# A change to a kernel

A Trainium2 kernel in Tile. Each change is traced through the code before it is run; then its result is given, and at the end why.

## The inputs

From the reference program:

~~~python
kernel_name = 'mk_gps_d1_gnn_r16_cd2c35'
~~~

The reference program's inputs, by name, type and shape:

~~~text
x: float32 [625, 1024]
src: int32 [20000]
dst: int32 [20000]
L0_gnn_W_self0: float32 [1024, 1024]
L0_gnn_W_neigh0: float32 [1024, 1024]
L0_gnn_b0: float32 [1024]
L0_gnn_W_self1: float32 [1024, 1024]
L0_gnn_W_neigh1: float32 [1024, 1024]
L0_gnn_b1: float32 [1024]
L0_mix_Wq: float32 [1024, 1024]
L0_mix_Wk: float32 [1024, 1024]
L0_mix_Wv: float32 [1024, 1024]
L0_mix_Wo: float32 [1024, 1024]
L0_mix_bo: float32 [1024]
L0_ffn_router_w: float32 [1024, 8]
L0_ffn_w1: float32 [8, 1024, 1024]
L0_ffn_w2: float32 [8, 1024, 1024]
L0_ffn_shared_gate_up: float32 [1024, 2048]
L0_ffn_shared_down: float32 [1024, 1024]
L0_ffn_shared_gate_w: float32 [1024, 1]
~~~

## The kernel

This version passes the check below. Parts that the changes do not touch are left out, as marked.

~~~python
from contextlib import ExitStack
import concourse.bass as bass
import concourse.tile as tile
from concourse import mybir
from concourse.bass import ds
from concourse._compat import with_exitstack
from concourse.masks import make_identity
F32 = mybir.dt.float32
F32R = mybir.dt.float32r
F16 = mybir.dt.float16
BF16 = mybir.dt.bfloat16
I32 = mybir.dt.int32
U32 = mybir.dt.uint32
AF = mybir.ActivationFunctionType
ALU = mybir.AluOpType
AX = mybir.AxisListType
N = 625
T = 128
NT = -(-N // T)
NP = N + 1
D = 1024
KT = D // 128
XP = NT * T
E = 20000
NG = 10
ET = 125
CH = E // (ET * NG)
EP = E // (2 * ET)
WIN = 128
SPAN = NP + WIN
BITS = 5
HW = 313
RING = 40
NE = 8
CAPS = (224, 224, 224, 160, 160, 160, 128, 128)
WIDE = 6
REG = sum(CAPS)
OVB = 8
ROWS = REG + OVB * 128
SPARE = NT * T - N
ALL = ROWS + -(-2 * SPARE // 32) * 32
TURNED = [(half, 2 * g + u) for g in range(2) for half in range(2) for u in range(2)]
RANKS = (0, 1, 2, 6, 3, 4, 5, 7)
WARM = 20
MORE = 3
PARTS = ((0, 314), (314, 312))
EPS = 1e-5
MAGIC = 1.5 * 2.0 ** 23
def rows(t):
    return slice(0, min(T, N - t * T))
def cols(t):
    return slice(t * T, min((t + 1) * T, N))
def pieces(t):
    n = min(T, N - t * T)
    m = n // 16 * 16
    return [(slice(t * T + a, t * T + b), slice(a, b)) for a, b in ((0, m), (m, n)) if b > a]
@with_exitstack
def gps_layer(ctx: ExitStack, tc: tile.TileContext, x, src, dst,
# ... lines 59 to 61 left out
    const = ctx.enter_context(tc.tile_pool(name="const", bufs=1))
    big = ctx.enter_context(tc.tile_pool(name="big", bufs=6))
    wts = ctx.enter_context(tc.tile_pool(name="wts", bufs=3))
    tmp = ctx.enter_context(tc.tile_pool(name="tmp", bufs=5))
    small = ctx.enter_context(tc.tile_pool(name="small", bufs=4))
    psum = ctx.enter_context(tc.tile_pool(name="psum", bufs=8, space=bass.MemoryType.PSUM))
    dram = ctx.enter_context(tc.tile_pool(name="dram", bufs=1, space=bass.MemoryType.DRAM))
    def slot_t(name, dt=F32R):
        t = big.tile([128, KT, XP], dt, name=name, tag="big")
        return t
    def slot_n(name, dt=F32):
        t = big.tile([128, NT, D], dt, name=name, tag="big")
        return t
    def bank(name="ps"):
        return psum.tile([128, 512], F32, name=name, tag="ps")
    def split(srcap, hi, lo, eng=None, order=lambda ins: ins):
        return (order(nc.scalar.copy(hi, srcap)), order((eng or nc.vector).tensor_sub(lo, srcap, hi.bitcast(F32))))
    class Stream:
        def __init__(self, ahead, pair=None):
            self.pair, self.one, self.ready = pair, None, []
            self.todo, self.loaded, self.ahead, self.raw = [], 0, ahead, {}
            self.used = 0
            self.stop, self.more = None, None
        def add(self, ap):
            self.todo.append(ap)
        def load(self, upto):
            while self.loaded < min(upto, len(self.todo), self.stop or upto):
                ap = self.todo[self.loaded]
                if callable(ap):
                    ap = self.todo[self.loaded] = ap()
                if self.one is not None:
                    r = self.one
                elif self.more is not None and self.loaded % 2:
                    r = self.more.tile([128, D], F32, name="wmore", tag="wmore", bufs=MORE)
                else:
                    r = wts.tile([128, D], F32, name="wraw", tag="wraw")
                v = r.rearrange("p (a b) -> p a b", b=ap.shape[2])
                dma = nc.sync.dma_start(v, ap)
                if self.loaded < 3:
                    tc.keep_in_program_order(dma)
                self.raw[self.loaded] = r
                self.loaded += 1
        def next(self, eng=None, **order):
            if self.ready:
                return self.ready.pop(0)
            i = self.used
            self.used += 1
            self.load(max(i + self.ahead, i + 1))
            ap = self.todo[i]
            r = self.raw.pop(i)
            if self.pair is not None:
                hi, lo = self.pair[:, i % 2, 0, :], self.pair[:, i % 2, 1, :]
            else:
                hi = wts.tile([128, D], F32R, name="whi", tag="whi")
                lo = wts.tile([128, D], F32R, name="wlo", tag="wlo")
            split(r, hi, lo, eng, **order)
            b = ap.shape[2]
            return (hi.rearrange("p (a b) -> p a b", b=b), lo.rearrange("p (a b) -> p a b", b=b))
    st = Stream(3)
    def cols_ap(w, o):
        return w.rearrange("(k p) n -> p k n", p=128)[:, :, o * 128:(o + 1) * 128]
    def rows_ap(w, half, u):
        return w.rearrange("(k p) n -> p k n", p=128)[:, 2 * u:2 * u + 2, half * 512:(half + 1) * 512]
    def row_aps(w):
        return [rows_ap(w, half, u) for half in range(2) for u in range(4)]
    def pair_aps(w):
        v = w.rearrange("(k p) n -> p k n", p=128)
        return [v[:, 4 * g:4 * g + 4, q * 256:(q + 1) * 256] for q in range(4) for g in range(2)]
    def add_ws(w, base=0):
        for o in range(KT):
            st.add(cols_ap(w, base + o))
    def add_ts(w):
        for ap in row_aps(w):
            st.add(ap)
    add_ws(wk)
    add_ws(ws0)
    add_ts(wq)
    add_ts(wv)
    add_ts(wo)
    add_ts(wn0)
    add_ts(wn1)
    add_ts(ws1)
    for o in range(KT):
        st.add(cols_ap(sgu, o))
        st.add(cols_ap(sgu, KT + o))
    def turned_aps(w):
        return [rows_ap(w, half, u) for half, u in TURNED]
    turns, turn_v = None, {}
    def ranked(w, aps, r, i):
        if r not in turn_v:
            turn_v[r] = nc.sync.value_load(turns[0:1, r:r + 1], min_val=0, max_val=NE - 1)
        return aps(w[ds(turn_v[r], 1)].rearrange("e k n -> (e k) n"))[i]
    for r in RANKS:
        for w, aps in ((w1, pair_aps), (w2, row_aps)) if r < WIDE else ((w1, row_aps), (w2, turned_aps)):
            for i in range(8):
                st.add(lambda w=w, aps=aps, r=r, i=i: ranked(w, aps, r, i))
    st.stop = len(st.todo)
    add_ts(sdown)
    def ts_half(xh, xl, accs, first=True, last=True, step=None):
        for u in range(4):
            wh, wl = st.next()
            for t in range(NT):
                c, acc = cols(t), accs[t][rows(t), :]
                for k in range(2):
                    kt = 2 * u + k
                    f = first and kt == 0
                    s = last and kt == KT - 1
                    nc.tensor.matmul(acc, xh[:, kt, c], wh[:, k, :], start=f, stop=False)
                    nc.tensor.matmul(acc, xh[:, kt, c], wl[:, k, :], start=False, stop=False)
                    nc.tensor.matmul(acc, xl[:, kt, c], wh[:, k, :], start=False, stop=s)
            if step:
                step(u)
    def ws_tile(xh, xl, accs, parts, last=True, w=None, step=None):
        wh, wl = w or st.next()
        for kt in range(KT):
            for (c0, n), ps in zip(parts, accs):
                c = slice(c0, c0 + n)
                s = last and kt == KT - 1
                nc.tensor.matmul(ps[:, :n], wh[:, kt, :], xh[:, kt, c], start=kt == 0, stop=False)
                nc.tensor.matmul(ps[:, :n], wh[:, kt, :], xl[:, kt, c], start=False, stop=False)
                nc.tensor.matmul(ps[:, :n], wl[:, kt, :], xh[:, kt, c], start=False, stop=s)
            if step:
                step()
    at_ctx = ExitStack()
    atp = at_ctx.enter_context(tc.tile_pool(name="atp", bufs=1))
    edge_ctx = ExitStack()
    edgep = edge_ctx.enter_context(tc.tile_pool(name="edgep", bufs=1))
    warm = const.tile([1, 1], F32, name="warm")
    nc.vector.memset(warm, 1.0)
    nc.scalar.activation(warm, warm, AF.Sqrt)
    ident = const.tile([128, 128], F32, name="ident")
    make_identity(nc, ident)
    iota = edgep.tile([128, HW], F16, name="iota")
    nc.gpsimd.iota(iota, pattern=[[1, HW]], base=0, channel_multiplier=0,
                   allow_small_or_imprecise_dtypes=True)
    cold = edgep.tile([128, 512], BF16, name="cold")
# ... lines 198 to 201 left out
    mid = edgep.tile([128, 1], F32, name="mid")
    nc.gpsimd.memset(mid, MAGIC)
    def stats(xt, mv, half=None, order=None):
        st6 = half if half is not None else small.tile([128, 2, 6], F32, name="bnst")
        for h in range(2):
            if half is None:
                order(nc.vector.bn_stats(st6[:mv.shape[0], h, :], xt[:, h * 512:(h + 1) * 512]))
        (order or (lambda ins: ins))(nc.vector.bn_aggr(mv, st6[:mv.shape[0]]))
    def inv_std(var, y, z, a, order=lambda ins: ins):
        order(nc.vector.tensor_scalar(a, var, EPS, None, op0=ALU.add))
        order(nc.scalar.activation(y, a, AF.Sqrt))
        order(nc.vector.reciprocal(y, y))
        order(nc.vector.tensor_mul(z, y, y))
        order(nc.vector.tensor_mul(z, z, a))
        order(nc.vector.tensor_scalar(z, z, -0.5, 1.5, op0=ALU.mult, op1=ALU.add))
        order(nc.vector.tensor_mul(y, y, z))
    def normalise(eng, yt, xt, mean, y, z):
        if eng is nc.vector:
            nc.vector.tensor_scalar(yt, xt, mean, y, op0=ALU.subtract, op1=ALU.mult)
        else:
            nc.vector.scalar_tensor_tensor(z, mean, -1.0, y, op0=ALU.mult, op1=ALU.mult)
            nc.scalar.activation(yt, xt, AF.Identity, bias=z, scale=y)
    def by_k(nat):
        return nat.rearrange("p (c k) -> p k c", k=KT)
    def to_t(nat, t, hi, lo, order=None, both={}):
        for g in range(2):
            ps = bank("pst").rearrange("p (a b) -> p a b", b=128)
            for k in range(4):
                kt = 4 * g + k
                tr = nc.tensor.transpose(ps[:, k, rows(t)], nat[:, kt], ident[rows(t), rows(t)])
                if order:
                    order(tr)
            done = split(ps[:, :, rows(t)], hi[:, 4 * g:4 * g + 4, cols(t)], lo[:, 4 * g:4 * g + 4, cols(t)],
                         **both)
        return done
    def pad(*tiles):
        for t in tiles:
            nc.vector.memset(t[:, :, N:NP].bitcast(F32), 0.0)
    def recip(dsttile, a, scratch):
        nc.vector.reciprocal(dsttile, a)
        nc.vector.scalar_tensor_tensor(scratch, dsttile, -1.0, a, op0=ALU.mult, op1=ALU.mult)
        nc.vector.tensor_scalar(scratch, scratch, 2.0, None, op0=ALU.add)
        nc.vector.tensor_mul(dsttile, dsttile, scratch)
    xnh, xnl = slot_t("xnh"), slot_t("xnl")
    pad(xnh, xnl)
    ei = edgep.tile([EP, 2, 2 * ET], I32, name="ei")
    xts = big.tile([128, NT, D], F32, name="xts", tag="big")
    keep = tc.keep_in_program_order
    def load_x(t):
        for r, p in pieces(t):
            keep(nc.sync.dma_start(xts[p, t, :], x[r, :]))
# ... lines 253 to 259 left out
    lnv = const.tile([128, NT, 2], F32, name="lnv")
    nc.vector.memset(lnv, 1.0)
    lnt = const.tile([128, 3, NT], F32, name="lnt")
    def first_stats(t):
        stats(xts[rows(t), t, :], lnv[rows(t), t, :], order=keep)
    def first_scale(t):
        inv_std(lnv[:T, t:t + 1, 1], *(lnt[:T, i, t:t + 1] for i in range(3)), order=keep)
        keep(nc.vector.scalar_tensor_tensor(lnt[:T, 1, t:t + 1], lnv[:T, t:t + 1, 0], -1.0, lnt[:T, 0, t:t + 1],
                                            op0=ALU.mult, op1=ALU.mult))
    def first_norm(t):
        p = rows(t)
        keep(nc.scalar.activation(xts[p, t, :], xts[p, t, :], AF.Identity,
                                  bias=lnt[p, 1, t:t + 1], scale=lnt[p, 0, t:t + 1]))
    def first_turn(t):
        return to_t(xts[rows(t), t, :].rearrange("p (k c) -> p k c", c=128), t, xnh, xnl, keep, dict(order=keep))
    edges = edgep.tile([EP, 2, 2 * ET], F32, name="edges")
    edt = edgep.tile([128, 2, 2, NG, CH // 2], F32, name="edt")
    esrc, edst = edt[:ET, 0], edt[:ET, 1]
    first_dst = edgep.tile([128, NG], F32, name="first_dst")
    first_col = edgep.tile([1, NG], I32, name="first_col")
    def turn_edges():
        pse = bank("psed")[:, :4 * EP].rearrange("p (a b) -> p a b", b=EP)
        for i in range(4):
            nc.tensor.transpose(pse[:ET, i, :], edges[:, i // 2, (i % 2) * ET:(i % 2 + 1) * ET], ident[:EP, :EP])
        keep(nc.scalar.copy(edt[:ET].rearrange("p a h g j -> p (a h) (g j)"), pse[:ET]))
        psf = bank("psf")
        nc.tensor.transpose(psf[:, :EP], edges[:, 1, 0:1].to_broadcast([EP, 128]), ident[:EP, :EP])
        keep(nc.scalar.copy(first_dst, psf[:, :EP].rearrange("p (g j) -> p g j", g=NG)[:, :, 0]))
    shared = big.tile([128, 8 * NP], F32, name="shared", tag="big")
    kbuf = shared[:, 5 * NP:].rearrange("p (i s) -> p i s", s=NP)
    ksum = const.tile([128, KT], F32, name="ksum")
    krs = const.tile([128, KT], F32, name="krs")
    kscr = const.tile([128, KT], F32, name="kscr")
    def keys_back(o):
        ke = kbuf[:, o % 3, :N]
        for t0, n in ((0, NT - 1), (NT - 1, 1)):
            ps = bank("pskt").rearrange("p (a b) -> p a b", b=128)
            p = rows(t0)
            for t in range(n):
                nc.tensor.transpose(ps[p, t, :], ke[:, cols(t0 + t)], ident)
            nc.scalar.copy(knat[p, t0:t0 + n, o * 128:(o + 1) * 128], ps[p, :n, :])
    def keys_exp(o):
        ke = kbuf[:, o % 3, :N]
        mx = small.tile([128, 2], F32, name="mx")
        nc.vector.reduce_max(mx[:, 0:1], ke, axis=AX.X)
        nc.vector.tensor_scalar(mx[:, 1:2], mx[:, 0:1], -1.0, None, op0=ALU.mult)
        nc.scalar.activation(ke, ke, AF.Exp, bias=mx[:, 1:2], accum_out=ksum[:, o:o + 1])
# ... lines 307 to 317 left out
        wh, wl = wks[o]
        c0, n = ((0, 2 * T), (2 * T, NP - 2 * T))[i] if o < 3 else PARTS[i]
        c, ps = slice(c0, c0 + n), kps[0]
        for kt in range(4 * h, 4 * h + 4):
# ... lines 322 to 332 left out
    def keys_steps(n):
        for _ in range(n):
            k = ks[0]
            ks[0] += 1
            if 8 <= k < 4 * KT + 8 and k % 4 == 0:
                keys_exp((k - 8) // 4)
            if 12 <= k < 4 * KT + 12 and k % 4 == 0:
                keys_back((k - 12) // 4)
            if k < 8 * KT:
                keys_step(k)
    def keys_weights(o):
        wks[o] = st.next(nc.gpsimd, order=keep)
# ... lines 345 to 373 left out
    field = edgep.tile([128, 2, NG, CH // 2], F32, name="field")
    srow = edgep.tile([128, 2, NG, CH // 2], F32, name="srow")
    unit = edgep.tile([128, 2, NG, CH // 2], I32, name="unit")
# ... lines 377 to 385 left out
    hot = big.tile([128, RING, 2 * WIN], F16, name="hot", tag="big")
    packed = edgep.tile([128, SPAN], F32, name="packed")
    nc.gpsimd.memset(packed, 0.0)
    def one_hot(h, i, g):
        e = (slice(0, ET), i // 8, g, slice(i % 8, i % 8 + 1))
        nc.vector.tensor_scalar(h[:ET, :WIN], iota[:ET, :WIN], edst[e], None, op0=ALU.is_equal)
        return nc.vector.tensor_scalar(h[:ET, WIN:], iota[:ET, :WIN], srow[e], unit[e].bitcast(F32),
                                       op0=ALU.is_equal, op1=ALU.mult)
    pa, made, counted, hots = [None], [0], [0], []
    def one_hots(n):
        for _ in range(n):
            c = made[0]
            if c < NG * CH:
                made[0] += 1
                hots.append(one_hot(hot[:, c % RING, :], c % CH, c // CH))
    def count_chunks(n):
        for _ in range(n):
# ... lines 403 to 418 left out
    b0n = const.tile([KT, 128], F32, name="b0n")
    nc.gpsimd.dma_start(b0n, b0.rearrange("(k p) -> k p", p=128))
    b0t = const.tile([128, KT], F32, name="b0t")
# ... lines 422 to 427 left out
    hself = slot_t("hself", F32)
# ... lines 429 to 432 left out
    ath = atp.tile([128, NT, XP], F32R, name="ath")
    degs = const.tile([128, 5, NT], F32, name="degs")
    nc.gpsimd.memset(degs, 0.0)
    two = const.tile([128, 2], F32R, name="two")
    nc.vector.memset(two.bitcast(F32), 1.0)
    def unpack():
        for s in range(NT - 1, 0, -1):
            step = 2.0 ** (BITS * (s - 2))
            part = tmp.tile([128, NP], F32, name="part", tag="tmp")
            nc.scalar.activation(part[:T], packed[:T, :NP], AF.Identity, bias=mid[:T], scale=1.0 / step)
            nc.vector.tensor_scalar(ath[:T, s, :NP], part[:T], MAGIC, None, op0=ALU.subtract)
            nc.vector.scalar_tensor_tensor(packed[:T, :NP], ath[:T, s, :NP].bitcast(F32), -step, packed[:T, :NP],
                                           op0=ALU.mult, op1=ALU.add)
        nc.scalar.activation(ath[:T, 0, :NP], packed[:T, :NP], AF.Identity, scale=2.0 ** (2 * BITS))
        nc.vector.reduce_max(degs[:T, 4, 1:2], ath[:T, NT - 1, :NP].bitcast(F32), axis=AX.X)
    def inverse_degrees():
        nc.vector.tensor_scalar(degs[:T, 1, :], degs[:T, 0, :], 1.0, None, op0=ALU.max)
        recip(degs[:T, 2, :], degs[:T, 1, :], degs[:T, 3, :])
    def degrees():
        ps = bank("psdg")
        for t in range(NT):
            for s in range(NT):
                nc.tensor.matmul(ps[rows(t), 2 * t:2 * t + 2], ath[rows(s), s, cols(t)], two[rows(s)],
                                 start=s == 0, stop=s == NT - 1)
        for a, b in ((0, NT - 1), (NT - 1, NT)):
            nc.vector.tensor_copy(degs[rows(a), 0, a:b],
                                  ps[rows(a), 2 * a:2 * b].rearrange("p (t k) -> p t k", k=2)[:, :, 0])
        inverse_degrees()
    rare = const.tile([1, 1], I32, name="rare")
    def look():
        nc.vector.reduce_sum(degs[:T, 4, 0:1], degs[:T, 0, :], axis=AX.X)
        ps = bank("psdm").rearrange("p (a b) -> p a b", b=128)
        for k in range(2):
            nc.tensor.transpose(ps[:1, k, :T], degs[:T, 4, k:k + 1], ident[:T, :T])
        few = const.tile([1, 2], F32, name="few")
        nc.vector.reduce_sum(few[:, 0:1], ps[:1, 0, :T], axis=AX.X)
        nc.vector.reduce_max(few[:, 1:2], ps[:1, 1, :T], axis=AX.X)
        nc.vector.tensor_scalar(few[:, 0:1], few[:, 0:1], float(E), None, op0=ALU.is_lt)
        nc.vector.scalar_tensor_tensor(rare, few[:, 1:2], 16.0, few[:, 0:1], op0=ALU.is_ge, op1=ALU.add)
    ard = dram.tile([NT * WIN, NP], F32, name="ard")
    atd = dram.tile([N, NP], F32R, name="atd")
    def recount():
        acc = tmp.tile([128, NP], F32, name="acc", tag="tmp")
        sep = tmp.tile([128, 2, HW], F32, name="sep", tag="tmp")
        ct = tmp.tile([128, HW], F32, name="ct", tag="tmp")
        nc.vector.tensor_tensor(edst, edst, first_dst[:ET, None, :, None].to_broadcast([ET, 2, NG, CH // 2]), op=ALU.add)
        nc.vector.tensor_scalar(field[:ET], esrc, float(HW), None, op0=ALU.is_ge)
        nc.vector.scalar_tensor_tensor(esrc, field[:ET], -float(HW), esrc, op0=ALU.mult, op1=ALU.add)
        nc.vector.tensor_scalar(field[:ET], field[:ET], 4095.0, 1.0, op0=ALU.mult, op1=ALU.add)
        with tc.For_i(0, NT, 1) as r:
            nc.vector.memset(acc, 0.0)
            with tc.For_i(0, NG, 1) as g:
                ps = bank("pa")
                for i in range(CH):
                    h = tmp.tile([128, WIN + HW + 1], F16, name="hrare", tag="tmp")
                    nc.vector.tensor_scalar(h[:ET, :WIN], iota[:ET, :WIN], edst[:, i // 8, ds(g, 1), i % 8], None, op0=ALU.is_equal)
                    nc.vector.tensor_scalar(h[:ET, WIN:WIN + HW], iota[:ET, :HW], esrc[:, i // 8, ds(g, 1), i % 8],
                                            field[:ET, i // 8, ds(g, 1), i % 8], op0=ALU.is_equal, op1=ALU.mult)
                    nc.tensor.matmul(ps[:, :HW], h[:ET, :WIN], h[:ET, WIN:WIN + HW], start=i == 0, stop=i == CH - 1)
                nc.scalar.activation(ct, ps[:, :HW], AF.Identity, bias=mid, scale=2.0 ** -12)
                nc.vector.tensor_scalar(sep[:, 1, :], ct, MAGIC, None, op0=ALU.subtract)
                nc.vector.scalar_tensor_tensor(sep[:, 0, :], sep[:, 1, :], -4096.0, ps[:, :HW],
                                               op0=ALU.mult, op1=ALU.add)
                nc.vector.tensor_add(acc, acc, sep.rearrange("p a s -> p (a s)"))
            nc.gpsimd.dma_start(ard[ds(r * WIN, WIN), :], acc)
            nc.vector.tensor_scalar(edst, edst, float(WIN), None, op0=ALU.subtract)
        for j in range(NT):
            aj = tmp.tile([128, NP], F32, name="aj", tag="tmp")
            nc.gpsimd.dma_start(aj[rows(j)], ard[cols(j), :])
            for s in range(NT):
                ps = bank("psat")
                nc.tensor.transpose(ps[rows(s), rows(j)], aj[rows(j), cols(s)], ident[rows(j), rows(j)])
                al = tmp.tile([128, T], F32R, name="al", tag="tmp")
                split(ps[rows(s), rows(j)], ath[rows(s), s, cols(j)], al[rows(s), rows(j)])
                nc.gpsimd.dma_start(atd[cols(s), cols(j)], al[rows(s), rows(j)])
        for t in range(NT):
            pt = bank("psdt")
            for s in range(NT):
                al = tmp.tile([128, T], F32R, name="al", tag="tmp")
                nc.gpsimd.dma_start(al[rows(s), rows(t)], atd[cols(s), cols(t)])
                nc.tensor.matmul(pt[rows(t), :2], ath[rows(s), s, cols(t)], two[rows(s)], start=s == 0, stop=False)
                nc.tensor.matmul(pt[rows(t), :2], al[rows(s), rows(t)], two[rows(s)], start=False, stop=s == NT - 1)
            nc.vector.tensor_copy(degs[rows(t), 0, t:t + 1], pt[rows(t), 0:1])
        inverse_degrees()
    def low_part(s):
        al = tmp.tile([128, NP], F32R, name="al", tag="tmp")
        nc.gpsimd.dma_start(al[rows(s), :N], atd[cols(s), :N])
        nc.vector.memset(al[rows(s), N:NP].bitcast(F32), 0.0)
        return al
    def inverse(t0, n):
        ps = bank("psd").rearrange("p (a b) -> p a b", b=128)
        for t in range(n):
            p = rows(t0 + t)
            nc.tensor.transpose(ps[:, t, p], degs[p, 2, t0 + t:t0 + t + 1].to_broadcast([p.stop, 128]), ident[p, p])
        c = slice(t0 * T, min((t0 + n) * T, N))
        nc.scalar.copy(dinv[:, c], ps.rearrange("p a b -> p (a b)")[:, :c.stop - c.start])
    xsd = dram.tile([ALL, D], F32, name="xsd")
    ysd = dram.tile([ALL, D], F32, name="ysd")
    zt = const.tile([128, 256], F32, name="zt")
    zrows = [(xsd, r) for r in range(0, ROWS, 256)] + [(ysd, r) for r in range(REG, ROWS, 256)]
    zrows = [(buf, r, min(256, ROWS - r)) for buf, r in zrows]
    def fill():
        for i, (buf, r, n) in enumerate(zrows):
            if i:
                nc.gpsimd.memset(zt, 0.0)
            else:
                nc.gpsimd.tensor_scalar(zt, hself[:, 7, :256], 0.0, 0.0, op0=ALU.max, op1=ALU.min)
            nc.gpsimd.dma_start(buf[r:r + n, :].rearrange("(p a) (c d) -> p (a c) d", p=128, d=256),
                                zt[:, None, :].to_broadcast([128, n // 32, 256]))
        nc.gpsimd.dma_start(ysd[ROWS:, :].rearrange("p (c d) -> p c d", d=256),
                            zt[:ALL - ROWS, None, :].to_broadcast([ALL - ROWS, 4, 256]))
    fill()
    qt = slot_t("qt", F32)
    def queries_back(half, t, q):
        qf, p = q.rearrange("p h d -> p (h d)"), rows(t)
        pt = bank("psqt").rearrange("p (a b) -> p a b", b=128)
        for k in range(4):
            nc.tensor.transpose(pt[:, k, p], qf[p, k * 128:(k + 1) * 128], ident[p, p])
        nc.scalar.copy(qt[:, 4 * half:4 * half + 4, cols(t)], pt[:, :, p])
    def queries(half, accs):
        for t in range(NT):
            p = rows(t)
            ps = accs[t][p, :].rearrange("p (h d) -> p h d", d=64)
            q = tmp.tile([128, 8, 64], F32, name="q", tag="tmp")
            qm = small.tile([128, 3, 8], F32, name="qm")
# ... lines 558 to 565 left out
    accs = [bank("psq") for _ in range(NT)]
    ts_half(xnh, xnl, accs)
    back = iter(list(queries(0, accs)))
    def queries_step(u):
        for a in (next(back, None), next(back, None)):
            if a:
                queries_back(*a)
        if u == 0:
            degrees()
        elif u == 1:
            look()
    accs = [bank("psq") for _ in range(NT)]
    ts_half(xnh, xnl, accs, step=queries_step)
    back = iter(list(queries(1, accs)))
    mid_ctx = ExitStack()
    midp = mid_ctx.enter_context(tc.tile_pool(name="midp", bufs=1))
    dinv = midp.tile([128, NP], F32, name="dinv")
    def values_step(half, u):
        if half == 0:
            for a in (next(back, None), next(back, None)):
                if a:
                    queries_back(*a)
        elif u > 1:
            inverse(*((0, NT - 1), (NT - 1, 1))[u - 2])
    vnat = None
    for half in range(2):
        accs = [bank("psv") for _ in range(NT)]
        ts_half(xnh, xnl, accs, step=lambda u: values_step(half, u))
        vnat = vnat or slot_n("vnat")
        for t in range(NT):
            (nc.scalar.copy if t % 2 else nc.vector.tensor_copy)(
                vnat[rows(t), t, half * 512:(half + 1) * 512], accs[t][rows(t), :])
    recip(krs, ksum, kscr)
    nc.vector.tensor_scalar(krs, krs, 0.125, None, op0=ALU.mult)
    cbd = midp.tile([128, KT, 128], F32, name="cbd")
    nc.gpsimd.memset(cbd, 0.0)
    for o in range(KT):
        ps = bank("psc")
        for t in range(NT):
            c = slice(o * 128, (o + 1) * 128)
            nc.tensor.matmul(ps[:, :128], knat[rows(t), t, c], vnat[rows(t), t, c], start=t == 0, stop=t == NT - 1)
        for h in range(2):
            r = slice(h * 64, (h + 1) * 64)
            nc.vector.tensor_scalar(cbd[r, o, r], ps[r, r], krs[r, o:o + 1], None, op0=ALU.mult)
    rare_v = nc.values_load(rare[0:1, 0:1], min_val=0, max_val=2)
    with tc.If(rare_v > 0, preferred_fallthrough_block=False):
        recount()
        inverse(0, NT - 1)
        inverse(NT - 1, 1)
    aoh, aol = slot_t("aoh"), slot_t("aol")
    for o in range(KT):
        for c0, n in PARTS:
            n = min(n, N - c0)
            ps = bank("psa")
            nc.tensor.matmul(ps[:, :n], cbd[:, o, :], qt[:, o, c0:c0 + n], start=True, stop=True)
            split(ps[:, :n], aoh[:, o, c0:c0 + n], aol[:, o, c0:c0 + n])
    bsums = big.tile([128, 2, D], F32, name="bsums", tag="big")
    bsum = bsums[:, 0, :]
# ... lines 624 to 626 left out
    accd = dram.tile([N, D], F32, name="accd")
    for half in range(2):
        hs = slice(half * 512, (half + 1) * 512)
        accs = [bank("pso") for _ in range(NT)]
        ts_half(aoh, aol, accs)
        for t in range(NT):
            xr = tmp.tile([128, 512], F32, name="xr", tag="tmp")
            p = rows(t)
            for r, q in pieces(t):
                nc.gpsimd.dma_start(xr[q], x[r, hs])
            nc.gpsimd.tensor_add(xr[p], xr[p], bsum[p, hs])
            nc.vector.tensor_add(xr[p], accs[t][p, :], xr[p])
            for r, q in pieces(t):
                nc.gpsimd.dma_start(accd[r, hs], xr[q])
    def neighbours(xh, xl, gh, gl):
        for half in range(2):
            hs = slice(half * 512, (half + 1) * 512)
            accs = [bank("psg") for _ in range(NT)]
            ts_half(xh, xl, accs)
            for t in range(NT):
                split(accs[t][rows(t), :], gh[rows(t), t, hs], gl[rows(t), t, hs])
    g0h, g0l = slot_n("g0h", F32R), slot_n("g0l", F32R)
    neighbours(xnh, xnl, g0h, g0l)
    with tc.If(rare_v > 0, preferred_fallthrough_block=False):
        for s in range(NT):
            al = low_part(s)
            for o in range(KT):
                for c0, n in PARTS:
                    ps = bank("pslo")
                    c = slice(c0, min(c0 + n, N))
                    nc.tensor.matmul(ps[:, :n], g0h[rows(s), s, o * 128:(o + 1) * 128], al[rows(s), c0:c0 + n],
                                     start=True, stop=True)
                    lt = tmp.tile([128, NP], F32, name="lt", tag="tmp")
                    nc.vector.tensor_mul(lt[:, c], ps[:, :min(n, N - c0)], dinv[:, c])
                    nc.vector.tensor_add(hself[:, o, c], hself[:, o, c], lt[:, c])
    hth, htl = slot_t("hth"), slot_t("htl")
    pad(hth, htl)
    def hidden_low(o, hr):
        nc.vector.scalar_tensor_tensor(htl[:, o, :N], hr[:, :N], 0.0, hth[:, o, :N].bitcast(F32),
                                       op0=ALU.max, op1=ALU.subtract)
    hrs = None
    for group in ((0, 1, 2), (3, 4, 5), (6, 7)):
        accs = {o: [bank("psag") for _ in PARTS] for o in group}
        def part(o, s, g, a, start=False, stop=False):
            for (c0, n), ps in zip(PARTS, accs[o]):
                nc.tensor.matmul(ps[:, :n], g[rows(s), s, o * 128:(o + 1) * 128], a[rows(s), s, c0:c0 + n],
                                 start=start, stop=stop)
        for o in group:
            part(o, 0, g0h, ath, start=True)
        for o in group:
            part(o, 0, g0l, ath)
            for s in range(1, NT):
                part(o, s, g0h, ath)
                part(o, s, g0l, ath, stop=s == NT - 1)
            hr = tmp.tile([128, NP], F32, name="hr", tag="tmp")
            for (c0, n), ps in zip(PARTS, accs[o]):
                c = slice(c0, min(c0 + n, N))
                nc.vector.tensor_mul(hr[:, c], ps[:, :min(n, N - c0)], dinv[:, c])
            nc.vector.tensor_add(hr[:, :N], hr[:, :N], hself[:, o, :N])
            nc.scalar.activation(hth[:, o, :N], hr[:, :N], AF.Relu)
            if o:
                hidden_low(o - 1, hrs)
            hrs = hr
    hidden_low(KT - 1, hrs)
    g1h, g1l = slot_n("g1h", F32R), slot_n("g1l", F32R)
    neighbours(hth, htl, g1h, g1l)
    x2 = slot_n("x2")
    for half in range(2):
        hs = slice(half * 512, (half + 1) * 512)
        accs = [bank("psx") for _ in range(NT)]
        ts_half(hth, htl, accs)
        for t in range(NT):
            p = rows(t)
            for r, q in pieces(t):
                nc.gpsimd.dma_start(x2[q, t, hs], accd[r, hs])
            nc.vector.tensor_add(x2[p, t, hs], accs[t][p, :], x2[p, t, hs])
    with tc.If(rare_v > 0, preferred_fallthrough_block=False):
        for s in range(NT):
            al = low_part(s)
            for t in range(NT):
                for half in range(2):
                    hs = slice(half * 512, (half + 1) * 512)
                    ps = bank("pslo")
                    p = rows(t)
                    nc.tensor.matmul(ps[p, :], al[rows(s), cols(t)], g1h[rows(s), s, hs], start=True, stop=True)
                    nc.vector.scalar_tensor_tensor(x2[p, t, hs], ps[p, :], degs[p, 2, t:t + 1], x2[p, t, hs],
                                                   op0=ALU.mult, op1=ALU.add)
    xst = const.tile([128, NT, 2, 6], F32, name="xst")
    def turn(tiles):
        for t in tiles:
            to_t(by_k(xfn[rows(t), t, :]), t, xfh, xfl, tc.keep_in_program_order)
    def last_mean(group, before=(), after={}):
        accs = {t: [bank("psm") for _ in range(2)] for t in group}
        def mean(t, s, a, g, start=False, stop=False):
            for h in range(2):
                nc.tensor.matmul(accs[t][h][rows(t), :], a[rows(s), s, cols(t)], g[rows(s), s, h * 512:(h + 1) * 512],
                                 start=start, stop=stop)
        for t in group:
            mean(t, 0, ath, g1h, start=True)
        for t in group:
            mean(t, 0, ath, g1l)
            for s in range(1, NT):
                if (t, s) == (group[0], 2):
                    turn(before)
                mean(t, s, ath, g1h)
                mean(t, s, ath, g1l, stop=s == NT - 1)
            for h in range(2):
                p = rows(t)
                xh = x2[p, t, h * 512:(h + 1) * 512]
                nc.vector.scalar_tensor_tensor(xh, accs[t][h][p, :], degs[p, 2, t:t + 1], xh,
                                               op0=ALU.mult, op1=ALU.add)
                nc.vector.bn_stats(xst[p, t, h, :], xh)
            last_norm(t)
            turn(after.get(t, ()))
# ... lines 741 to 743 left out
    def last_norm(t):
        p = rows(t)
        stats(None, lnv[p, t, :], xst[:, t])
        y, z, a = (lnt[p, i, t:t + 1] for i in range(3))
        inv_std(lnv[p, t, 1:2], y, z, a)
        normalise(nc.scalar if t < NT - 1 else nc.vector, by_k(xfn[p, t, :]),
                  x2[p, t, :].rearrange("p (k c) -> p k c", k=KT), lnv[p, t, 0:1], y, z)
# ... lines 751 to 755 left out
    late = ctx.enter_context(tc.tile_pool(name="late", bufs=1))
    rwf = late.tile([128, KT, 10], F32, name="rwf")
# ... lines 758 to 760 left out
    rwp = late.tile([128, KT, 2, 10], F32R, name="rwp")
    rwz = late.tile([128, KT, 2, 10], F32R, name="rwz")
# ... lines 763 to 765 left out
    lgt = late.tile([20, XP], F32, name="lgt")
    nc.gpsimd.memset(lgt[:, NP:], 0.0)
    def logits():
        for c0, n in PARTS:
            ps = bank("psr")
            c = slice(c0, c0 + n)
            for kt in range(KT):
                nc.tensor.matmul(ps[:20, :n], rwp[:, kt], xfh[:, kt, c], start=kt == 0, stop=False)
                nc.tensor.matmul(ps[:20, :n], rwz[:, kt], xfl[:, kt, c], start=False, stop=kt == KT - 1)
            nc.vector.tensor_copy(lgt[:20, c], ps[:20, :n])
    SPARTS = ((0, 3 * T), (3 * T, NP - 3 * T))
    def shared_mul(o, g, u):
        for i, (c0, n) in enumerate(SPARTS):
            n = min(n, N - c0)
            sx = tmp.tile([128, 3 * T], F32, name="sgt", tag="tmp")
            nc.scalar.activation(sx[:, :n], g[i][:, :n], AF.Silu)
            nc.vector.tensor_mul(sx[:, :n], sx[:, :n], u[i][:, :n])
            split(sx[:, :n], sth[:, o, c0:c0 + n], stl[:, o, c0:c0 + n])
# ... lines 784 to 796 left out
    it8 = late.tile([128, NE], F32, name="it8")
    nc.gpsimd.iota(it8, pattern=[[1, NE]], base=0, channel_multiplier=0,
                   allow_small_or_imprecise_dtypes=True)
    onesb = late.tile([128, 128], BF16, name="onesb")
    nc.vector.memset(onesb, 1.0)
    before = late.tile([128, 128], BF16, name="before")
    jp = late.tile([128, 128], F32, name="jp")
    nc.gpsimd.iota(jp, pattern=[[1, 128]], base=0, channel_multiplier=-1,
                   allow_small_or_imprecise_dtypes=True)
    nc.vector.tensor_scalar(before, jp, 0.0, None, op0=ALU.is_gt)
    def rt(name, *shape, dt=F32):
        return late.tile([128, *shape], dt, name=name)
# ... lines 809 to 811 left out
    def after_scatters(dma):
        for name in scatters:
            tc.add_manual_dep(dma.ins, name, mybir.DependencyInfo(
                mybir.DependencyClass.Sync, mybir.DependencyReason.DATA), reason="the rows of every token")
    def expert_load(row, n):
        xb = late.tile([128, 2 * D], F32, name="xb")
        if n == 128:
            after_scatters(nc.gpsimd.dma_start(xb[:, :D], xsd[ds(row, 128), :]))
        else:
            for q in range(4):
                after_scatters(nc.gpsimd.dma_start(
                    xb[q * 32:(q + 1) * 32, :8 * n].rearrange("r (t f) -> r t f", f=256),
                    xsd[ds(row, n), q * 256:(q + 1) * 256].rearrange("(t r) f -> r t f", r=32)))
        return xb
    def expert_in(xb, n):
        if n == 128:
            xs = big.tile([128, 2, KT, 128], F32R, name="xs", tag="big")
# ... lines 829 to 833 left out
        else:
            xs = big.tile([128, KT, 2, n], F32R, name="xs", tag="big")
            for t0 in range(0, n // 32, 4):
# ... lines 837 to 839 left out
                for g in range(2):
                    k = slice(4 * g, 4 * g + 4)
                    raw = tmp.tile([128, 4, 32 * tb], F32, name="raw", tag="tmp")
# ... lines 843 to 846 left out
    def first(r):
        return sum(CAPS[:r])
# ... lines 849 to 851 left out
    for o in range(1, KT):
# ... lines 853 to 881 left out
        if o == 3:
# ... lines 883 to 949 left out
            for t in range(NT):
                for k in range(2):
# ... lines 952 to 954 left out
                    tc.declare_no_dep(sc.ins, group="scatter", reason="every slot is written once")
                    tc.add_to_no_dep_group("scatter", sc.ins)
                    scatters.append(sc.ins.name)
        ga = [bank("psga") for _ in SPARTS]
        ws_tile(xfh, xfl, ga, SPARTS)
# ... lines 960 to 963 left out
        shared_mul(o, ga, up)
    st.more, st.ahead = late, 3 + MORE
    def expert_wide(row, n, xs, between):
        rest = n - 128
        beside = rest <= 64
        he = big.tile([128, KT, 2 * n], F32R, name="he", tag="big")
        main, more = n + (rest if beside else 0), n + (0 if beside else 128)
        for q in range(KT // 2):
            ps = [bank("pse") for _ in range(2)]
            for g in range(2):
                wh, wl = st.next()
                for a in range(2):
                    for k in range(4):
                        kt = 4 * g + k
                        c = slice(a * 128, (a + 1) * 128)
                        def low():
                            nc.tensor.matmul(ps[a][:, :n], wl[:, k, c], xs[:, kt, 0, :], start=False, stop=False)
                        if kt == KT - 1:
                            low()
                        nc.tensor.matmul(ps[a][:, :2 * n], wh[:, k, c], xs[:, kt], start=kt == 0, stop=kt == KT - 1)
                        if kt < KT - 1:
                            low()
            s = tmp.tile([128, 2, n], F32, name="set", tag="tmp")
            for a in range(2):
                nc.scalar.copy(s[:, a, :], ps[a][:, n:2 * n])
                nc.vector.tensor_add(s[:, a, :], ps[a][:, :n], s[:, a, :])
            nc.scalar.activation(s, s, AF.Silu)
            h2 = he[:, 2 * q:2 * q + 2]
            if beside:
                nc.scalar.copy(h2[:, :, :n], s)
                for a0, b0, m in ((0, main, 128), (128, more, rest)):
                    nc.vector.tensor_sub(h2[:, :, b0:b0 + m], s[:, :, a0:a0 + m], h2[:, :, a0:a0 + m].bitcast(F32))
            else:
                split(s, h2[:, :, :n], h2[:, :, n:])
        r = between() if between else None
        for half in range(2):
            accs = [bank("psy") for _ in range(2)]
            for u in range(4):
                wh, wl = st.next()
                rows_product(accs[0], lambda kt, p: he[:, kt, p * main:p * main + 128], u, wh, wl)
                if beside:
                    for k in range(2):
                        kt = 2 * u + k
                        f, e = kt == 0, kt == KT - 1
                        both = (accs[1][:2 * rest], he[:, kt, 128:128 + 2 * rest], wh[:, k, :])
                        low = (accs[1][:rest], he[:, kt, 128:n], wl[:, k, :])
                        for m in (low, both) if e else (both, low):
                            nc.tensor.matmul(*m, start=f and m is both, stop=e and m is both)
                else:
                    rows_product(accs[1][:rest], lambda kt, p: he[:, kt, 128 + p * n:n + p * n], u, wh, wl)
            expert_out(row, accs[:1], half, nc.vector.tensor_copy)
            y = tmp.tile([128, 512], F32, name="y", tag="tmp")
            if beside:
                nc.scalar.copy(y[:rest], accs[1][rest:2 * rest])
                nc.vector.tensor_add(y[:rest], accs[1][:rest], y[:rest])
            else:
                nc.vector.tensor_copy(y[:rest], accs[1][:rest])
            nc.gpsimd.dma_start(ysd[ds(row + 128, rest), half * 512:(half + 1) * 512], y[:rest])
        return r
    def expert_out(row, accs, half, copy):
        for b, acc in enumerate(accs):
            y = tmp.tile([128, 512], F32, name="y", tag="tmp")
            copy(y, acc)
            nc.gpsimd.dma_start(ysd[ds(row + b * 128, 128), half * 512:(half + 1) * 512], y)
    def rows_product(acc, h, u, wh, wl):
        for k in range(2):
            kt = 2 * u + k
            nc.tensor.matmul(acc, h(kt, 0), wh[:, k, :], start=kt == 0, stop=False)
            nc.tensor.matmul(acc, h(kt, 0), wl[:, k, :], start=False, stop=False)
            nc.tensor.matmul(acc, h(kt, 1), wh[:, k, :], start=False, stop=kt == KT - 1)
    def expert_narrow(row, xs, nxt, between=None):
        he = big.tile([128, 2, KT, 128], F32R, name="he", tag="big")
        s = [None, None]
        def turn(g):
            ps = bank("psht").rearrange("p (a b) -> p a b", b=128)
            for k in range(4):
                nc.tensor.transpose(ps[:, k, :], s[g][:, k * 128:(k + 1) * 128], ident)
            split(ps, he[:, 0, 4 * g:4 * g + 4, :], he[:, 1, 4 * g:4 * g + 4, :])
        for half in range(2):
# ... lines 1043 to 1048 left out
            s[half] = tmp.tile([128, 512], F32, name="set", tag="tmp")
            nc.scalar.activation(s[half], acc, AF.Silu)
        r = between() if between else None
        accs = [bank("psy") for _ in range(2)]
        for i, (half, u) in enumerate(TURNED):
# ... lines 1054 to 1057 left out
        for half in range(2):
            expert_out(row, accs[half:half + 1], half, nc.scalar.copy)
        return r
    for i, r in enumerate(RANKS):
        between = None
        if i < NE - 1:
            n = CAPS[RANKS[i + 1]]
            xb = expert_load(first(RANKS[i + 1]), n)
            between = lambda: expert_in(xb, n)
        if r < WIDE:
            xs = expert_wide(first(r), CAPS[r], xs, between)
        else:
            xs = expert_narrow(first(r), xs, st.next, between)
    st.stop = None
    st.load(st.used + st.ahead)
    st.ready = [st.next(), st.next()]
    n_over = nc.values_load(oi[0:1, OVB:OVB + 1], min_val=0, max_val=OVB)
    with tc.If(n_over > 0):
        with tc.For_i(0, n_over, 1) as j:
            ej = nc.values_load(oi[0:1, ds(j, 1)], min_val=0, max_val=NE - 1)
            row = REG + j * 128
            ovw = big.tile([128, 2, 2, D], F32R, name="ovw", tag="big")
            ov = Stream(1, pair=ovw)
            for w, aps in ((w1, row_aps), (w2, turned_aps)):
                for a in aps(w[ds(ej, 1)].rearrange("e k n -> (e k) n")):
                    ov.add(a)
            xb = expert_load(row, 128)
            ov.one = xb[:, D:]
            expert_narrow(row, expert_in(xb, 128), ov.next)
    ys = [slot_n(f"ys{k}") for k in range(2)]
    for t in range(NT):
        for k in range(2):
# ... lines 1090 to 1092 left out
    for half in range(2):
        hs = slice(half * 512, (half + 1) * 512)
        accs = [bank("psz") for _ in range(NT)]
# ... lines 1096 to 1104 left out
_INS = ['x', 'src', 'dst', 'L0_gnn_W_self0', 'L0_gnn_W_neigh0', 'L0_gnn_b0', 'L0_gnn_W_self1',
# ... lines 1106 to 1108 left out
_OUTS = [((N, D), 'float32')]
def kernel(**inputs):
# ... lines 1111 to 1117 left out
    for name in _INS:
        a = _np.ascontiguousarray(inputs[name])
        arrays[f"in_{name}_dram"] = a
        args.append(nc.dram_tensor(f"in_{name}_dram", a.shape, _mybir.dt.from_np(a.dtype), kind="ExternalInput").ap())
    for i, (shape, dtype) in enumerate(_OUTS):
        dt = _mybir.dt.from_np(_np.dtype(dtype))
        args.append(nc.dram_tensor(f"out_{i}_dram", shape, dt, kind="ExternalOutput").ap())
# ... lines 1125 to 1130 left out
~~~

## The check

Each version is built for the chip and then run in the instruction-level simulator with its race detector on. The run must end, and the outputs must be finite and agree with the reference within bounds. A version can fail by a data race, a semaphore race, a deadlock, NaN or inf, wrong values, a read of memory that it has not written, or a refusal by the build. The simulator fills memory that was never written with NaN and refuses most reads of bytes that still belong to an earlier tile. Tile gives a tile its slot at its first write; tiles of one tag take their slots in the order in which the code first writes them, while other ready work may be reordered; a deadlock over slots is found when the kernel is built.

## Change 1, to the kernel above

~~~diff
--- before.py
+++ after.py
@@ -137,8 +137,8 @@
     add_ws(ws0)
     add_ts(wq)
     add_ts(wv)
+    add_ts(wn0)
     add_ts(wo)
-    add_ts(wn0)
     add_ts(wn1)
     add_ts(ws1)
     for o in range(KT):
@@ -168,9 +168,10 @@
                     s = last and kt == KT - 1
                     nc.tensor.matmul(acc, xh[:, kt, c], wh[:, k, :], start=f, stop=False)
                     nc.tensor.matmul(acc, xh[:, kt, c], wl[:, k, :], start=False, stop=False)
-                    nc.tensor.matmul(acc, xl[:, kt, c], wh[:, k, :], start=False, stop=s)
+                    end = nc.tensor.matmul(acc, xl[:, kt, c], wh[:, k, :], start=False, stop=s)
             if step:
                 step(u)
+        return end
     def ws_tile(xh, xl, accs, parts, last=True, w=None, step=None):
         wh, wl = w or st.next()
         for kt in range(KT):
@@ -607,11 +608,35 @@
         for h in range(2):
             r = slice(h * 64, (h + 1) * 64)
             nc.vector.tensor_scalar(cbd[r, o, r], ps[r, r], krs[r, o:o + 1], None, op0=ALU.mult)
+    def neighbours(xh, xl, gh, gl):
+        for half in range(2):
+            hs = slice(half * 512, (half + 1) * 512)
+            accs = [bank("psg") for _ in range(NT)]
+            ts_half(xh, xl, accs)
+            for t in range(NT):
+                split(accs[t][rows(t), :], gh[rows(t), t, hs], gl[rows(t), t, hs])
+    g0h, g0l = slot_n("g0h", F32R), slot_n("g0l", F32R)
+    neighbours(xnh, xnl, g0h, g0l)
     rare_v = nc.values_load(rare[0:1, 0:1], min_val=0, max_val=2)
-    with tc.If(rare_v > 0, preferred_fallthrough_block=False):
-        recount()
-        inverse(0, NT - 1)
-        inverse(NT - 1, 1)
+    def low_parts():
+        for s in range(NT):
+            al = low_part(s)
+            for o in range(KT):
+                for c0, n in PARTS:
+                    ps = bank("pslo")
+                    c = slice(c0, min(c0 + n, N))
+                    nc.tensor.matmul(ps[:, :n], g0h[rows(s), s, o * 128:(o + 1) * 128], al[rows(s), c0:c0 + n],
+                                     start=True, stop=True)
+                    lt = tmp.tile([128, NP], F32, name="lt", tag="tmp")
+                    nc.vector.tensor_mul(lt[:, c], ps[:, :min(n, N - c0)], dinv[:, c])
+                    nc.vector.tensor_add(hself[:, o, c], hself[:, o, c], lt[:, c])
+    def low_step(half, u):
+        if (half, u) == (1, 1):
+            with tc.If(rare_v > 0, preferred_fallthrough_block=False):
+                recount()
+                inverse(0, NT - 1)
+                inverse(NT - 1, 1)
+                low_parts()
     aoh, aol = slot_t("aoh"), slot_t("aol")
     for o in range(KT):
         for c0, n in PARTS:
@@ -628,7 +653,7 @@
     for half in range(2):
         hs = slice(half * 512, (half + 1) * 512)
         accs = [bank("pso") for _ in range(NT)]
-        ts_half(aoh, aol, accs)
+        end = ts_half(aoh, aol, accs, step=lambda u: low_step(half, u))
         for t in range(NT):
             xr = tmp.tile([128, 512], F32, name="xr", tag="tmp")
             p = rows(t)
@@ -638,27 +663,6 @@
             nc.vector.tensor_add(xr[p], accs[t][p, :], xr[p])
             for r, q in pieces(t):
                 nc.gpsimd.dma_start(accd[r, hs], xr[q])
-    def neighbours(xh, xl, gh, gl):
-        for half in range(2):
-            hs = slice(half * 512, (half + 1) * 512)
-            accs = [bank("psg") for _ in range(NT)]
-            ts_half(xh, xl, accs)
-            for t in range(NT):
-                split(accs[t][rows(t), :], gh[rows(t), t, hs], gl[rows(t), t, hs])
-    g0h, g0l = slot_n("g0h", F32R), slot_n("g0l", F32R)
-    neighbours(xnh, xnl, g0h, g0l)
-    with tc.If(rare_v > 0, preferred_fallthrough_block=False):
-        for s in range(NT):
-            al = low_part(s)
-            for o in range(KT):
-                for c0, n in PARTS:
-                    ps = bank("pslo")
-                    c = slice(c0, min(c0 + n, N))
-                    nc.tensor.matmul(ps[:, :n], g0h[rows(s), s, o * 128:(o + 1) * 128], al[rows(s), c0:c0 + n],
-                                     start=True, stop=True)
-                    lt = tmp.tile([128, NP], F32, name="lt", tag="tmp")
-                    nc.vector.tensor_mul(lt[:, c], ps[:, :min(n, N - c0)], dinv[:, c])
-                    nc.vector.tensor_add(hself[:, o, c], hself[:, o, c], lt[:, c])
     hth, htl = slot_t("hth"), slot_t("htl")
     pad(hth, htl)
     def hidden_low(o, hr):
@@ -671,8 +675,9 @@
             for (c0, n), ps in zip(PARTS, accs[o]):
                 nc.tensor.matmul(ps[:, :n], g[rows(s), s, o * 128:(o + 1) * 128], a[rows(s), s, c0:c0 + n],
                                  start=start, stop=stop)
-        for o in group:
-            part(o, 0, g0h, ath, start=True)
+        with tc.issue_after(end.ins):
+            for o in group:
+                part(o, 0, g0h, ath, start=True)
         for o in group:
             part(o, 0, g0l, ath)
             for s in range(1, NT):
@@ -691,26 +696,30 @@
     g1h, g1l = slot_n("g1h", F32R), slot_n("g1l", F32R)
     neighbours(hth, htl, g1h, g1l)
     x2 = slot_n("x2")
+    def mean_low_step(half, u):
+        if (half, u) != (1, 1):
+            return
+        with tc.If(rare_v > 0, preferred_fallthrough_block=False):
+            for s in range(NT):
+                al = low_part(s)
+                for t in range(NT):
+                    for h in range(2):
+                        hs = slice(h * 512, (h + 1) * 512)
+                        ps = bank("pslo")
+                        p = rows(t)
+                        nc.tensor.matmul(ps[p, :], al[rows(s), cols(t)], g1h[rows(s), s, hs], start=True, stop=True)
+                        nc.vector.scalar_tensor_tensor(x2[p, t, hs], ps[p, :], degs[p, 2, t:t + 1], x2[p, t, hs],
+                                                       op0=ALU.mult, op1=ALU.add)
     for half in range(2):
         hs = slice(half * 512, (half + 1) * 512)
         accs = [bank("psx") for _ in range(NT)]
-        ts_half(hth, htl, accs)
+        for t in range(NT):
+            for r, q in pieces(t):
+                nc.gpsimd.dma_start(x2[q, t, hs], accd[r, hs])
+        end = ts_half(hth, htl, accs, step=lambda u: mean_low_step(half, u))
         for t in range(NT):
             p = rows(t)
-            for r, q in pieces(t):
-                nc.gpsimd.dma_start(x2[q, t, hs], accd[r, hs])
             nc.vector.tensor_add(x2[p, t, hs], accs[t][p, :], x2[p, t, hs])
-    with tc.If(rare_v > 0, preferred_fallthrough_block=False):
-        for s in range(NT):
-            al = low_part(s)
-            for t in range(NT):
-                for half in range(2):
-                    hs = slice(half * 512, (half + 1) * 512)
-                    ps = bank("pslo")
-                    p = rows(t)
-                    nc.tensor.matmul(ps[p, :], al[rows(s), cols(t)], g1h[rows(s), s, hs], start=True, stop=True)
-                    nc.vector.scalar_tensor_tensor(x2[p, t, hs], ps[p, :], degs[p, 2, t:t + 1], x2[p, t, hs],
-                                                   op0=ALU.mult, op1=ALU.add)
     xst = const.tile([128, NT, 2, 6], F32, name="xst")
     def turn(tiles):
         for t in tiles:
@@ -721,8 +730,9 @@
             for h in range(2):
                 nc.tensor.matmul(accs[t][h][rows(t), :], a[rows(s), s, cols(t)], g[rows(s), s, h * 512:(h + 1) * 512],
                                  start=start, stop=stop)
-        for t in group:
-            mean(t, 0, ath, g1h, start=True)
+        with tc.issue_after(end.ins):
+            for t in group:
+                mean(t, 0, ath, g1h, start=True)
         for t in group:
             mean(t, 0, ath, g1l)
             for s in range(1, NT):
@@ -966,8 +976,8 @@
     def expert_wide(row, n, xs, between):
         rest = n - 128
         beside = rest <= 64
-        he = big.tile([128, KT, 2 * n], F32R, name="he", tag="big")
-        main, more = n + (rest if beside else 0), n + (0 if beside else 128)
+        he = big.tile([128, KT, 384 if beside else 512], F32R, name="he", tag="big")
+        main, more = 256, n if beside else 384
         for q in range(KT // 2):
             ps = [bank("pse") for _ in range(2)]
             for g in range(2):
@@ -994,7 +1004,7 @@
                 for a0, b0, m in ((0, main, 128), (128, more, rest)):
                     nc.vector.tensor_sub(h2[:, :, b0:b0 + m], s[:, :, a0:a0 + m], h2[:, :, a0:a0 + m].bitcast(F32))
             else:
-                split(s, h2[:, :, :n], h2[:, :, n:])
+                split(s, h2[:, :, :n], h2[:, :, 256:256 + n])
         r = between() if between else None
         for half in range(2):
             accs = [bank("psy") for _ in range(2)]
@@ -1010,7 +1020,7 @@
                         for m in (low, both) if e else (both, low):
                             nc.tensor.matmul(*m, start=f and m is both, stop=e and m is both)
                 else:
-                    rows_product(accs[1][:rest], lambda kt, p: he[:, kt, 128 + p * n:n + p * n], u, wh, wl)
+                    rows_product(accs[1][:rest], lambda kt, p: he[:, kt, 128 + p * 256:n + p * 256], u, wh, wl)
             expert_out(row, accs[:1], half, nc.vector.tensor_copy)
             y = tmp.tile([128, 512], F32, name="y", tag="tmp")
             if beside:
@@ -1072,7 +1082,7 @@
     st.load(st.used + st.ahead)
     st.ready = [st.next(), st.next()]
     n_over = nc.values_load(oi[0:1, OVB:OVB + 1], min_val=0, max_val=OVB)
-    with tc.If(n_over > 0):
+    with tc.If(n_over > 0, preferred_fallthrough_block=False):
         with tc.For_i(0, n_over, 1) as j:
             ej = nc.values_load(oi[0:1, ds(j, 1)], min_val=0, max_val=NE - 1)
             row = REG + j * 128
~~~

### Trace

1. The hunks, in order.
- Stream: `add_ts(wn0)` now precedes `add_ts(wo)`.
- `ts_half` returns its last matmul as `end`.
- `neighbours(xnh, xnl, g0h, g0l)` moves ahead of `aoh, aol`; this touches tag "big" (`bufs=6`) and banks "psg".
- The two rare blocks merge into `low_step`, traced inside `ts_half(aoh, aol, ...)` at half 1, u 1, with five "pso" banks open.
- The first `part` matmuls go under `tc.issue_after(end.ins)`.
- The `x2` loads from `accd` move before `ts_half`; the third rare block becomes `mean_low_step` at (1, 1).
- The first `mean` matmuls go under `issue_after`.
- `he` in `expert_wide` becomes 384 or 512 wide, with `main = 256`.
- The overflow `If` gains `preferred_fallthrough_block=False`.

2. Stream order. Consumers after the change: queries (wq), values (wv), `neighbours(xnh…)` (wn0), output projection (wo), `neighbours(hth…)` (wn1), `x2` (ws1). The `add_ts` list now reads wq, wv, wn0, wo, wn1, ws1, eight pieces each and eight `st.next()` per consumer. Weights and consumers match.

3. Slots of "big": do six suffice at the new write of `g0h`, `g0l`? Tiles of the tag in code order: `xnh`, `xnl`, `xts`, `shared`, `hot`, `knat`, `hself`, `qt` and `vnat`. The allocation of `knat` is in lines left out; `keys_back` writes `knat[p, t0:t0 + n, o * 128:(o + 1) * 128]`, the shape [128, NT, D] of `slot_n`.
- During the `cbd` loop: `xnh`, `xnl`, `hself`, `qt`, `vnat`, `knat` make at most 6.
- `knat` and `vnat` are last read by `matmul(ps[:, :128], knat…, vnat…)`, which precedes `neighbours`. Their slots pass to `g0h`, `g0l`: live are `xnh`, `xnl`, `hself`, `qt`, `g0h`, `g0l`, which is 6.
- `xnh`, `xnl` are last read by half 1 of `neighbours`. `aoh`, `aol` take those slots: `hself`, `qt`, `g0h`, `g0l`, `aoh`, `aol`, again 6.
- `qt` is last read by the "psa" matmuls; `bsums` takes its slot.

4. Does any release in step 3 wait on something that waits for the slot? The first write of `g0h` is the split of half 0, needing the wn0 matmuls of half 0 and, for its slot, the `cbd` matmuls done, and the latter need `knat`, `vnat` and one bank. The first write of `aoh` is the split of a "psa" bank and needs all wn0 matmuls done. A "psa" matmul needs only `cbd` and `qt`, so it is ready early and could hold a bank; tiles of tag "ps" are first written in code order, so all ten "psg" banks get slots before any "psa" bank. Half 0 holds 5 banks, half 1 takes 3 free ones and two more after the half 0 splits. No cycle forms.

5. `hth`, `htl`. Live after the projection starts: `hself`, `g0h`, `g0l`, `aoh`, `aol`, `bsums`. `pad(hth, htl)` needs two of these released. `aoh`, `aol` end with `end`, the last wo matmul; `pad` then writes. `bsums[:, 1]` is used in lines left out, and its lifetime is not altered by the diff. `g1h`, `g1l` follow after `g0h`, `g0l`, `hself` die, and `x2` makes `hth`, `htl`, `g1h`, `g1l`, `x2` plus at most `bsums`: 6.

6. Banks inside the first `If`. At (1, 1) the five "pso" banks of half 1 are held across the block, leaving 3 of 8. The half 0 banks are released by `tensor_add(xr[p], accs[t][p, :], xr[p])`, traced before the block and independent of it. Inside, "pa", "psat", "psdt", "psd", "pslo" are each written, read and dropped before a third is required: 3 suffice. Do the inner `start=True` matmuls clear the open groups' bits? The Trainium skill, PSUM — Partial Sum Buffer, limits the clear to the bank holding the output; every `bank()` is a whole 2 KiB bank of its own, so the open sums survive.

7. Slots of "tmp" (`bufs=5`) and "wts" in the block. `recount` holds `acc`, `sep`, `ct` and one `h`: 4. The half 0 `xr` tiles end with their stores to `accd`, traced earlier. `wh`, `wl` for u = 2 are drawn after the block, and prefetched "wraw" tiles are not touched within it.

8. Reads inside and around the block. `low_parts` reads `g0h` (written in step 3), `dinv` (written by `inverse` in `values_step` and again in the block), `atd` (written by `recount` just before) and `hself`. `edst`, `field`, `mid`, `iota` belong to `edgep`, whose closing is in lines left out. `part`, the `hr` multiply, `mean_low_step` and `last_mean`, which read `ath`, `dinv` or `degs[:, 2]`, are all traced after the block, so they see the recounted values when it runs.

9. `issue_after(end.ins)`. `end` is a TensorE matmul outside any `If`. Group (0, 1, 2) asks 6 "psag" banks while 5 "pso" banks drain; the drain needs `xr` loads and `bsum`, neither of which depends on "psag". The edge points forward in code order. For `mean`, `end` is rebound at module level of the function to the last ws1 matmul before `last_mean` runs; `part` used the earlier binding at its own trace time. Both edges are acyclic.

10. `x2`. Half 0: load, matmuls, add. Half 1: load `x2[q, t, 512:1024]` from `accd`, then at u = 1 the block adds into both halves, h = 0 already summed and h = 1 already loaded; the final `tensor_add` adds the banks afterwards. `pieces(4)` covers rows 0:112 and 112:113 of 113, so every read row is loaded. Addition order changes only rounding.

11. `he`, n = 224: rest 96, `beside` false, width 512. Split writes hi to 0:224, lo to 256:480. `he[:, kt, p * main:p * main + 128]` reads 0:128 and 256:384. The rest reads 128:224 and 384:480. Gaps 224:256 and 480:512 stay unread. Size 8·512·4 = 16384 B, under the 20480 B slot.

12. `he`, n = 160: rest 32, `beside` true, width 384. `main, more = 256, n if beside else 384` parses as (256, 160). Hi goes to 0:160; lo of the first 128 to 256:384; lo of the rest to 160:192. `both` reads 128:192 (hi rest, lo rest), `low` reads 128:160, the main product reads 0:128 and 256:384. The gap 192:256 is never read.

13. The overflow `If` takes a keyword that selects block placement; its body is unchanged.

14. Weighing. No step ended in a fault. The residual risks are a slot deadlock at build, since "big" sits at exactly 6 through steps 3 to 5, and conditional blocks placed inside open accumulation groups. The riskiest new access is the first write of `aoh`, closed by the last wn0 matmul in `ts_half(xh, xl, accs)` releasing `xnh`, `xnl` with "psg" banks granted before "psa". The forecast is a pass.

Verdict before the run: it passes the check (chance of passing: 66 in 100).

### Result

The version deadlocked.

~~~text
DeadlockException: Deadlock detected!
Tile pa_3587 (needed by I-3554, BassTileConditionalBlock from kernel.py::635) is waiting for a slot of tag 'ps' of pool 'psum' (bufs=8); only 5 of that tag's slots are held (by pso_3477, pso_3478, pso_3479, pso_3480, pso_3481), but this control-flow block can't start until as many are free as its body uses.
Tile whi_4801 (needed by I-4803, InstTensorCopy from kernel.py::78) is waiting for a slot of tag 'whi' (without tag= or offset=, a tile's tag is its name) of pool 'wts' (bufs=3); all of that tag's slots are held by whi_4693, whi_4729, whi_4765.
Tile wraw_4850 (needed by I-4851, InstDMACopy from kernel.py::99) is waiting for a slot of tag 'wraw' (without tag= or offset=, a tile's tag is its name) of pool 'wts' (bufs=3); all of that tag's slots are held by wraw_4727, wraw_4763, wraw_4799.
If the tiles on a line above must be live at the same time, raise bufs= for their tag or give some of them another tag.
  line 1135, in kernel: with _tile.TileContext(nc) as tc:
~~~

## Why change 1 failed

Another version passed the same check. Against the failing version (the hunks that bear on the fault; 2 others are left out):

~~~diff
--- before.py
+++ after.py
@@ -168,10 +168,12 @@
                     s = last and kt == KT - 1
                     nc.tensor.matmul(acc, xh[:, kt, c], wh[:, k, :], start=f, stop=False)
                     nc.tensor.matmul(acc, xh[:, kt, c], wl[:, k, :], start=False, stop=False)
-                    end = nc.tensor.matmul(acc, xl[:, kt, c], wh[:, k, :], start=False, stop=s)
+                    nc.tensor.matmul(acc, xl[:, kt, c], wh[:, k, :], start=False, stop=s)
             if step:
                 step(u)
-        return end
+    def hold(accs):
+        for t in range(NT):
+            nc.tensor.matmul(accs[t][rows(t), :128], zt[:, rows(t)], zt[:, :128], start=False, stop=False)
     def ws_tile(xh, xl, accs, parts, last=True, w=None, step=None):
         wh, wl = w or st.next()
         for kt in range(KT):
@@ -630,13 +632,14 @@
                     lt = tmp.tile([128, NP], F32, name="lt", tag="tmp")
                     nc.vector.tensor_mul(lt[:, c], ps[:, :min(n, N - c0)], dinv[:, c])
                     nc.vector.tensor_add(hself[:, o, c], hself[:, o, c], lt[:, c])
-    def low_step(half, u):
+    def low_step(half, u, accs):
         if (half, u) == (1, 1):
             with tc.If(rare_v > 0, preferred_fallthrough_block=False):
                 recount()
                 inverse(0, NT - 1)
                 inverse(NT - 1, 1)
                 low_parts()
+                hold(accs)
     aoh, aol = slot_t("aoh"), slot_t("aol")
     for o in range(KT):
         for c0, n in PARTS:
@@ -653,7 +656,7 @@
     for half in range(2):
         hs = slice(half * 512, (half + 1) * 512)
         accs = [bank("pso") for _ in range(NT)]
-        end = ts_half(aoh, aol, accs, step=lambda u: low_step(half, u))
+        ts_half(aoh, aol, accs, step=lambda u: low_step(half, u, accs))
         for t in range(NT):
             xr = tmp.tile([128, 512], F32, name="xr", tag="tmp")
             p = rows(t)
@@ -696,7 +698,7 @@
     g1h, g1l = slot_n("g1h", F32R), slot_n("g1l", F32R)
     neighbours(hth, htl, g1h, g1l)
     x2 = slot_n("x2")
-    def mean_low_step(half, u):
+    def mean_low_step(half, u, accs):
         if (half, u) != (1, 1):
             return
         with tc.If(rare_v > 0, preferred_fallthrough_block=False):
@@ -710,13 +712,14 @@
                         nc.tensor.matmul(ps[p, :], al[rows(s), cols(t)], g1h[rows(s), s, hs], start=True, stop=True)
                         nc.vector.scalar_tensor_tensor(x2[p, t, hs], ps[p, :], degs[p, 2, t:t + 1], x2[p, t, hs],
                                                        op0=ALU.mult, op1=ALU.add)
+            hold(accs)
     for half in range(2):
         hs = slice(half * 512, (half + 1) * 512)
         accs = [bank("psx") for _ in range(NT)]
         for t in range(NT):
             for r, q in pieces(t):
                 nc.gpsimd.dma_start(x2[q, t, hs], accd[r, hs])
-        end = ts_half(hth, htl, accs, step=lambda u: mean_low_step(half, u))
+        ts_half(hth, htl, accs, step=lambda u: mean_low_step(half, u, accs))
         for t in range(NT):
             p = rows(t)
             nc.vector.tensor_add(x2[p, t, hs], accs[t][p, :], x2[p, t, hs])
~~~

The deciding rule comes from the message: a control-flow block "can't start until as many are free as its body uses".

`low_step` opens `tc.If(rare_v > 0, …)` at `(half, u) == (1, 1)`, while `pso_3477` to `pso_3481` hold 5 of 8 "ps" slots. The body names 113 "ps" tiles (1 + 25 + 5 + 2 + 80). Its demand is not printed, but it exceeds the 3 free slots, so `pa_3587` waits.

The five banks are released only by `tensor_add(xr[p], accs[t][p, :], xr[p])`. The message does not name this edge. Likely `xr`, of tag "tmp", must be first written after the block's `acc`, `sep` and `ct`, which closes the cycle. The `whi` and `wraw` lines are likely consequences. In the passing kernel each `If` stood where no accumulator group was open.

The other version adds `hold(accs)` inside both blocks: matmuls of the zero tile `zt` with `start=False` onto the open banks. These add zero and make `accs` tiles of the body, likely counted within its demand. This satisfies the builder's count without freeing a bank.

The repaired version is not run on a chip.

On a chip. The build stops while the instructions are being ordered, so no program exists and nothing reaches a chip.

The trace in hindsight. Step 6 went wrong: "each written, read and dropped before a third is required: 3 suffice". Its counts, 5 held and 3 free, were right. It assumed without checking that tiles inside an `If` draw slots one at a time, as straight-line code does. The printed code showed a body cycling 113 "ps" tiles while five banks it never touches stay live across it; no printed `If` of the passing kernel had that.

Step 7 cleared only "The half 0 `xr` tiles". Step 9 said the drain needs "`xr` loads and `bsum`, neither of which depends on "psag"". Neither asked whether the half 1 `xr`, traced after the block under tag "tmp", waits on the block, which the check's first-write order likely forces.

Step 10 counted no banks for `mean_low_step`, which has the same shape with five "psx" banks (not reached in the message). Step 14 listed such blocks as a residual risk but ranked `aoh` above them.

To carry over. When a `tc.If` moves into a stretch where tiles of a tag stay live across it, compare the free slots with what the whole body demands at entry, not with its peak overlap. Also check whether releasing the held tiles needs a tile of a tag that the block writes first.
